# A change to a kernel

A Trainium2 kernel in Tile for eight cores. Each change is traced through the code before it is run; then its result is given, and at the end why.

## The inputs

From the reference program:

~~~python
kernel_name = 'mk_macaron_d1_jaxref_r8_068b1b'
_drawn_inputs = setup_float32
def setup_float32(seed: int=0):
    np.random.seed(seed)
    _w = jnp.asarray
    def _L0_attn_setup():
        import jax, jax.numpy as jnp
        import numpy as np
        HEADS = 16
        PHI = (1.0 + np.sqrt(5.0)) / 2.0
        def phi_bias(L):
            pos = jnp.arange(L, dtype=jnp.float32) * PHI % 1.0
            dist = jnp.abs(pos[:, None] - pos[None, :])
            return jnp.log(jnp.exp(-dist) + 1e-08)
        key = jax.random.key(0)
        k1, k2, k3, k4 = jax.random.split(key, 4)
        B, L, D = (2, 256, 128)
        x = jax.random.normal(k1, (B, L, D), dtype=jnp.float32)
        w_qkv = jax.random.normal(k2, (D, 3 * D), dtype=jnp.float32) * D ** (-0.5)
        w_proj = jax.random.normal(k3, (D, D), dtype=jnp.float32) * D ** (-0.5)
        b_proj = jax.random.normal(k4, (D,), dtype=jnp.float32) * 0.01
        return {'x': x, 'w_qkv': w_qkv, 'w_proj': w_proj, 'b_proj': b_proj}
    _L0_attn_in = _L0_attn_setup()
    def _L0_ffn_setup():
        import jax, jax.numpy as jnp
        import numpy as np
        DIM = 128
        HIDDEN = 512
        E = 8
        B, S = (2, 512)
        key = jax.random.key(0)
        ks = jax.random.split(key, 8)
        sd = 1.0 / np.sqrt(DIM)
        sh = 1.0 / np.sqrt(HIDDEN)
        return {'x': jax.random.normal(ks[0], (B, S, DIM), dtype=jnp.float32), 'router_w': jax.random.uniform(ks[1], (DIM, E), jnp.float32, -sd, sd), 'router_b': jax.random.uniform(ks[2], (E,), jnp.float32, -sd, sd), 'w1': jax.random.uniform(ks[3], (E, DIM, 2 * HIDDEN), jnp.float32, -sd, sd), 'b1': jax.random.uniform(ks[4], (E, 2 * HIDDEN), jnp.float32, -sd, sd), 'w2': jax.random.uniform(ks[5], (E, HIDDEN, DIM), jnp.float32, -sh, sh), 'b2': jax.random.uniform(ks[6], (E, DIM), jnp.float32, -sh, sh)}
    _L0_ffn_in = _L0_ffn_setup()
    _d = {'L0_attn_x': _L0_attn_in['x'], 'L0_attn_w_qkv': _L0_attn_in['w_qkv'], 'L0_attn_w_proj': _L0_attn_in['w_proj'], 'L0_attn_b_proj': _L0_attn_in['b_proj'], 'L0_ffn_router_w': _L0_ffn_in['router_w'], 'L0_ffn_router_b': _L0_ffn_in['router_b'], 'L0_ffn_w1': _L0_ffn_in['w1'], 'L0_ffn_b1': _L0_ffn_in['b1'], 'L0_ffn_w2': _L0_ffn_in['w2'], 'L0_ffn_b2': _L0_ffn_in['b2']}
    _x0 = _d['L0_attn_x']
    _d['L0_attn_x'] = jax.random.normal(jax.random.fold_in(jax.random.key(0), 1), (4, 1024, 128), dtype=_x0.dtype)
    del _x0
    return _d
def setup_float32(seed=0):
    import zlib
    import numpy as np
    out = dict(_drawn_inputs(seed))
    spreads = {}
    factors = {'L0_attn_b_proj': 3.85, 'L0_ffn_b1': 3.219}
    for name, (base, spread) in spreads.items():
        noise = np.random.default_rng([zlib.crc32(name.encode()), seed]).standard_normal(out[name].shape)
        drawn = base * np.exp(spread * noise) if base else spread * noise
        out[name] = jnp.asarray(drawn.astype(out[name].dtype))
    for name, factor in factors.items():
        out[name] = (out[name] * factor).astype(out[name].dtype)
    return out
def setup_inputs():
    return {k: jnp.asarray(v).astype(jnp.bfloat16) for k, v in setup_float32(0).items()}
~~~

## The kernel

This version passes the check below.

~~~python
from contextlib import nullcontext
import numpy as np
import ml_dtypes
import concourse.bass as bass
import concourse.tile as tile
from concourse import mybir
from concourse.replica_groups import get_cc_xor_peer_info
BF = mybir.dt.bfloat16
F16 = mybir.dt.float16
F32 = mybir.dt.float32
I32 = mybir.dt.int32
AF = mybir.ActivationFunctionType
ALU = mybir.AluOpType
AX = mybir.AxisListType
ET = mybir.EngineType
H, DH, D, L, E, HID = 16, 8, 128, 1024, 8, 512
SCALE = DH ** -0.5
EPS = 1e-5
SAFE = 75.0
CAP = 64
G8 = [list(range(8))]
def input_shard_spec():
    return {"L0_attn_x": ("core_a", ("core_b", "hbm"), None)}
def _tables():
    phi = np.float32((1.0 + np.sqrt(5.0)) / 2.0)
    pos = (np.arange(L, dtype=np.float32) * phi) % np.float32(1.0)
    w = np.exp(-np.abs(pos[:, None] - pos[None, :])) + np.float32(1e-8)
    p = np.arange(128)
    tok = [np.concatenate([256 * q + 2 * p + f for f in range(2)]) for q in range(4)]
    mult = np.zeros((4, 128, 8, 256), np.float32)
    qrow = np.zeros((4, 2, 128, 1024), np.float32)
    for q in range(4):
        k = np.concatenate([tok[q ^ j] for j in range(4)])
        for kt in range(8):
            mult[q, :, kt, :] = w[np.ix_(k[128 * kt:128 * kt + 128], tok[q])]
        for f in range(2):
            qrow[q, f] = np.log(w[np.ix_(256 * q + 2 * p + f, k)]) / np.float32(SCALE)
    return mult.reshape(4, 128, 2048).astype(ml_dtypes.bfloat16), qrow
def kernel(tc: tile.TileContext, ins: dict, outs: list) -> None:
    nc = tc.nc
    x_in, out = ins["L0_attn_x"], outs[0]
    rw_in, rb_in = ins["L0_ffn_router_w"], ins["L0_ffn_router_b"]
    w1_in, b1_in, w2_in, b2_in = ins["L0_ffn_w1"], ins["L0_ffn_b1"], ins["L0_ffn_w2"], ins["L0_ffn_b2"]
    wqkv_in, wp_in, bp_in = ins["L0_attn_w_qkv"], ins["L0_attn_w_proj"], ins["L0_attn_b_proj"]
    bf16 = ml_dtypes.bfloat16
    mult_np, qrow_np = _tables()
    hd = np.arange(128)
    misc = np.zeros((128, 185), np.float32)
    misc[:, 0:8] = np.arange(8)
    misc[:, 8] = (hd % 32) == 8
    misc[:, 9:25] = (hd[:, None] // 8) == np.arange(16)[None, :]
    misc[:, 25:153] = (hd[:, None] // 8) == (hd[None, :] // 8)
    misc[:, 153:161] = CAP * np.arange(8)
    misc[:, 161:165] = hd[:, None] + 128 * np.arange(4)[None, :]
    misc[:, 181:185] = (hd[:, None] // 32) == np.arange(4)[None, :]
    consts = np.zeros((128, 920), np.float32)
    consts[:, 0:128] = np.eye(128)
    consts[:, 128:256] = hd[:, None] < hd[None, :]
    consts[0:8, 256:768] = np.arange(512)[None, :] // CAP == np.arange(8)[:, None]
    consts[0:2, 768:896] = np.arange(128)[None, :] // CAP == np.arange(2)[:, None]
    consts[0, 896:912] = CAP * (np.arange(16) % 8)
    consts_d = nc.inline_tensor(consts.astype(bf16), name="consts_d")
    iota_d = nc.inline_tensor(np.tile(np.arange(512, dtype=np.float16), (128, 1)), name="iota_d")
    misc_d = nc.inline_tensor(misc, name="misc_d")
    mult_d = nc.inline_tensor(mult_np, name="mult_d")
    qrow_d = nc.inline_tensor(qrow_np, name="qrow_d")
    quarter = nc.sync.partition_id() % 4
    with (
        tc.sbuf_pool(name="const", bufs=1) as cp,
        tc.sbuf_pool(name="work", bufs=3) as wk,
        tc.sbuf_pool(name="two", bufs=2) as wk2,
        tc.sbuf_pool(name="slow", bufs=1) as sp1,
        tc.sbuf_pool(name="pbp", bufs=8) as ppool,
        tc.psum_pool(name="pbig", bufs=2) as pbig,
        tc.psum_pool(name="pav", bufs=1) as pav,
        tc.psum_pool(name="pmm", bufs=3) as pmm,
    ):
        x_sb = [cp.tile([128, 2, 128], BF, name=f"x_sb{c}") for c in range(2)]
        for c in range(2):
            nc.sync.dma_start(x_sb[c][:], x_in[c, :, :].rearrange("(p f) d -> p f d", f=2))
        con = cp.tile([128, 920], BF, name="con")
        nc.scalar.dma_start(con[:], consts_d[:, :])
        identb, upper, e8, e2 = con[:, 0:128], con[:, 128:256], con[:, 256:768], con[0:2, 768:896]
        baser = con[0:1, 896:920]
        rwb = cp.tile([128, 8], BF, name="rwb")
        nc.scalar.dma_start(rwb[:], rw_in[:, :])
        rbb = cp.tile([128, 8], BF, name="rbb")
        nc.scalar.dma_start(rbb[:], rb_in[:].unsqueeze(0).to_broadcast([128, 8]))
        misc_sb = cp.tile([128, 185], F32, name="misc_sb")
        nc.scalar.dma_start(misc_sb[:], misc_d[:, :])
        iota8, onecol, hsel, blk = misc_sb[:, 0:8], misc_sb[:, 8:9], misc_sb[:, 9:25], misc_sb[:, 25:153]
        base8, pcol, quad = misc_sb[:, 153:161], misc_sb[:, 161:165], misc_sb[:, 181:185]
        iota = cp.tile([128, 512], F16, name="iota")
        nc.scalar.dma_start(iota[:], iota_d[:, :])
        wqkv_sb = cp.tile([128, 384], BF, name="wqkv_sb")
        nc.scalar.dma_start(wqkv_sb[:], wqkv_in[:, :])
        b1_sb = cp.tile([128, 1024], BF, name="b1_sb")
        wz = cp.tile([128, 512], BF, name="wz")
        ones = cp.tile([128, 128], BF, name="ones")
        nc.vector.memset(ones[:], 1.0)
        nc.vector.memset(wz[:], 0.0)
        nc.vector.memset(b1_sb[:], 0.0)
        nc.scalar.dma_start(b1_sb[0:8, :], b1_in[:, :])
        b2_sb = cp.tile([8, 128], BF, name="b2_sb")
        nc.scalar.dma_start(b2_sb[:], b2_in[:, :])
        b2p = cp.tile([2, 512], BF, name="b2p")
        nc.scalar.dma_start(b2p[:].rearrange("j (s d) -> j s d", s=4), b2_in[:, :].rearrange("(s j) d -> j s d", j=2))
        w1_sb = [cp.tile([128, 2, 1024], BF, name=f"w1_sb{i}") for i in range(4)]
        for i in range(4):
            nc.sync.dma_start(w1_sb[i][:], w1_in[2 * i:2 * i + 2, :, :].rearrange("e d f -> d e f"))
        w2_sb = [cp.tile([128, 8, 128], BF, name=f"w2_sb{i}") for i in range(4)]
        for i in range(4):
            nc.sync.dma_start(w2_sb[i][:], w2_in[:, i * 128:(i + 1) * 128, :].rearrange("e p d -> p e d"))
        wp_sb = cp.tile([128, 128], BF, name="wp_sb")
        nc.sync.dma_start(wp_sb[:], wp_in[:, :])
        bpb = cp.tile([128, 128], BF, name="bpb")
        nc.sync.dma_start(bpb[:], bp_in[:].unsqueeze(0).to_broadcast([128, 128]))
        wmul = cp.tile([128, 8, 256], BF, name="wmul")
        nc.sync.dma_start(wmul[:].rearrange("p k q -> p (k q)"),
                          mult_d[bass.ds(quarter, 1), :, :].rearrange("o p k -> (o p) k"))
        negh = cp.tile([128, 2], F32, name="negh")
        nc.vector.memset(negh[:], -0.5)
        zer = cp.tile([1, 512], BF, name="zer")
        nc.vector.memset(zer[:], 0.0)
        wq_pad = cp.tile([128, 2, 16, 32], BF, name="wq_pad")
        nc.vector.memset(wq_pad[:], 0.0)
        v_sb = [cp.tile([128, 8, 16, 9], BF, name=f"v_sb{c}") for c in range(2)]
        fin = [cp.tile([128, 8, 256], BF, name=f"fin{c}") for c in range(2)]
        for c in range(2):
            nc.vector.memset(v_sb[c][:, :, :, 8:9], 1.0)
        identf = cp.tile([128, 128], F32, name="identf")
        nc.vector.tensor_copy(identf[:], identb)
        rwf = cp.tile([128, 8], F32, name="rwf")
        nc.vector.tensor_copy(rwf[:], rwb[:])
        prw = pmm.tile([128, 512], F32, name="prw", tag="mm")
        nc.tensor.matmul(prw[:, 0:8], lhsT=ones[:], rhs=rwb[:], start=True, stop=True)
        rwc = cp.tile([128, 8], F32, name="rwc")
        nc.vector.scalar_tensor_tensor(rwc[:], prw[:, 0:8], -1.0 / D, rwf[:], ALU.mult, ALU.add)
        b2x = cp.tile([8, 128], BF, name="b2x")
        b2y = cp.tile([2, 512], BF, name="b2y")
        flag = cp.tile([128, 1], I32, name="flag")
        wide = [False]
        def bank(tag):
            t = pmm.tile([128, 512], F32, name=tag, tag="mm")
            return t[:, :]
        def pair(tag, big):
            if not (big and wide[0]):
                return bank("pg" + tag), bank("pa" + tag)
            t = pbig.tile([128, 1024], F32, name="ph" + tag, tag="big")
            return t[:, 0:512], t[:, 512:1024]
        def set_wide(on):
            wide[0] = on
        def copy(act, o, i):
            return nc.scalar.copy(o, i) if act else nc.vector.tensor_copy(o, i)
        def warm(n):
            if aux:
                for _ in range(n):
                    nc.tensor.matmul(aux[0][:, 256:512], lhsT=ones[:], rhs=wz[:, 0:256], start=True, stop=True)
        aux = []
        def set_warm(on):
            aux[:] = [pav.tile([128, 512], F32, name="aux", tag="av")] if on else []
        def after(ins):
            return tc.issue_after(ins.ins) if ins is not None else nullcontext()
        def padding(r):
            nc.scalar.activation(b2y[:], b2p[:], AF.Copy, scale=2.0)
            nc.scalar.activation(b2x[:], b2_sb[:], AF.Copy, scale=2.0)
            with after(lastpow[0]):
                nc.gpsimd.tensor_copy(wq_pad[:, :, :, 0:8],
                                      wqkv_sb[:, 0:256].rearrange("p (s h d) -> p s h d", s=2, h=16))
        def bound():
            gp = aux[0]
            with after(ra["mc"]):
                for s_ in range(2):
                    ws = wqkv_sb[:, 128 * s_:128 * s_ + 128]
                    nc.tensor.matmul(gp[:, 128 * s_:128 * s_ + 128], lhsT=ws, rhs=ws, start=True, stop=True)
            gr = cp.tile([128, 2, 128], F32, name="gr")
            nc.scalar.copy(gr[:].rearrange("p s k -> p (s k)"), gp[:, 0:256])
            gm = cp.tile([128, 2, 128], F32, name="gm")
            nc.gpsimd.tensor_tensor(gm[:], gr[:], blk.unsqueeze(1).to_broadcast([128, 2, 128]), ALU.mult)
            yield
            cur = (gm[:, 1, :], gm[:, 0, :])
            big = cp.tile([128, 2], F32, name="bigb")
            for lv in range(3):
                nc.tensor.matmul(gp[:, 0:128], lhsT=cur[1], rhs=cur[0], start=True, stop=True)
                nc.tensor.matmul(gp[:, 128:256], lhsT=cur[0], rhs=cur[1], start=True, stop=True)
                nx = cp.tile([128, 256], F32, name=f"gx{lv}")
                nc.scalar.copy(nx[:], gp[:, 0:256])
                yield
                if lv == 1:
                    nr, nx = nx, cp.tile([128, 256], F32, name="gxc")
                    nc.gpsimd.tensor_scalar(nx[:], nr[:], 1e4, -1e4, ALU.min, ALU.max)
                    ab = cp.tile([128, 128], F32, name="gab")
                    nc.gpsimd.tensor_tensor(ab[:], nx[:, 0:128], nx[:, 0:128], ALU.mult)
                    nc.vector.tensor_reduce(big[:, 0:1], ab[:], AX.X, ALU.max)
                    yield
                cur = (nx[:, 0:128], nx[:, 128:256])
            tr = cp.tile([128, 128], F32, name="gtr")
            nc.gpsimd.tensor_tensor(tr[:], cur[0], cur[1], ALU.mult)
            gs = cp.tile([128, 1], F32, name="gs")
            nc.vector.tensor_reduce(gs[:], tr[:], AX.X, ALU.add)
            yield
            nc.tensor.matmul(gp[:, 0:16], lhsT=gs[:].to_broadcast([128, 128]), rhs=hsel, start=True, stop=True)
            nc.tensor.matmul(gp[:, 128:256], lhsT=big[:, 0:1].to_broadcast([128, 128]), rhs=identf[:],
                             start=True, stop=True)
            fm = cp.tile([128, 2], F32, name="gfm")
            nc.vector.tensor_reduce(fm[:, 0:1], gp[:, 0:16], AX.X, ALU.max)
            nc.vector.tensor_reduce(fm[:, 1:2], gp[:, 128:256], AX.X, ALU.max)
            ok = cp.tile([128, 2], F32, name="gok")
            nc.vector.tensor_scalar(ok[:, 0:1], fm[:, 0:1], (SAFE / (1.01 * 128 * SCALE)) ** 16, None, ALU.is_le)
            nc.vector.tensor_scalar(ok[:, 1:2], fm[:, 1:2], 1e6, None, ALU.is_le)
            safe = cp.tile([128, 1], F32, name="safe")
            nc.vector.tensor_tensor(safe[:], ok[:, 0:1], ok[:, 1:2], ALU.mult)
            nc.vector.tensor_scalar(flag[:], safe[:], 0.5, None, ALU.is_lt)
            yield
        def load_flag(t, engines):
            return nc.values_load(t[0:1, 0:1], engines=engines, min_val=0, max_val=1,
                                  skip_runtime_bounds_check_because="the flag is the result of a comparison")
        lastpow = [None]
        lastmm = [None]
        def ln_stats(xv, tag, first=None):
            st = wk.tile([128, 2, 6], F32, name="st_" + tag, tag="st")
            mv = wk.tile([128, 2, 2], F32, name="mv_" + tag, tag="mv")
            with after(first):
                for i in range(2):
                    nc.vector.bn_stats(st[:, i, :], xv[:, i, :])
            for i in range(2):
                nc.vector.bn_aggr(mv[:, i, :], st[:, i, :])
            ve = wk.tile([128, 2], F32, name="ve_" + tag, tag="ve")
            nc.vector.tensor_scalar(ve[:], mv[:, :, 1], EPS, None, ALU.add)
            rs = wk.tile([128, 2], F32, name="rs_" + tag, tag="rs")
            lastpow[0] = nc.gpsimd.tensor_tensor(rs[:], ve[:], negh[:], ALU.pow)
            return mv, rs
        def turn(xv, tag, act):
            pt = pmm.tile([128, 1024], BF, name=f"pt_{tag}", tag="mm")
            for i in range(2):
                nc.tensor.transpose(pt[:, i * 128:(i + 1) * 128], xv[:, i, :], identb)
            xT = wk.tile([128, 256], F32, name=f"xT_{tag}", tag="xT")
            copy(act, xT[:], pt[:, 0:256])
            return xT
        def route(xv, turned, tag, r, lone):
            mv, rs = ln_stats(xv, tag, r.get("first"))
            xnb = wk.tile([128, 2, 128], BF, name=f"xnb_{tag}", tag="xnb")
            def normed(eng):
                for i in range(2):
                    r["cb"] = eng.tensor_scalar(xnb[:, i, :], xv[:, i, :], mv[:, i, 0:1], rs[:, i:i + 1],
                                                ALU.subtract, ALU.mult)
            if not lone:
                normed(nc.gpsimd)
            xT = turned()
            pl = bank(f"pl_{tag}")
            for i in range(2):
                ml = nc.tensor.matmul(pl[:, 8 * i:8 * i + 8], lhsT=xT[:, i * 128:(i + 1) * 128], rhs=rwc[:],
                                      start=True, stop=True)
            if lone:
                with after(ml):
                    warm(lone)
            yield
            lg = wk.tile([128, 2, 8], F32, name=f"lg_{tag}", tag="lg")
            for i in range(2):
                nc.vector.scalar_tensor_tensor(lg[:, i, :], pl[:, 8 * i:8 * i + 8], rs[:, i:i + 1], rbb[:],
                                               ALU.mult, ALU.add)
            yield
            mx = wk.tile([128, 2, 8], F32, name=f"mx_{tag}", tag="mx")
            ix = wk.tile([128, 2, 8], mybir.dt.uint32, name=f"ix_{tag}", tag="ix")
            for i in range(2):
                nc.vector.max(mx[:, i, :], lg[:, i, :])
            for i in range(2):
                nc.vector.max_index(ix[:, i, :], mx[:, i, :], lg[:, i, :])
            mk = wk.tile([128, 2, 8], F32, name=f"mk_{tag}", tag="mk")
            mkb = wk.tile([128, 2, 8], BF, name=f"mkb_{tag}", tag="mkb")
            for t in (mkb, mk):
                mo = nc.vector.tensor_tensor(t[:], iota8.unsqueeze(1).to_broadcast([128, 2, 8]),
                                        ix[:, :, 0:1].to_broadcast([128, 2, 8]), ALU.is_equal)
            if lone:
                with after(mo):
                    normed(nc.vector)
            yield
            pc = bank(f"pc_{tag}")
            nc.tensor.matmul(pc[:, 0:24], lhsT=ones[0:1, :], rhs=baser, start=True, stop=False, skip_group_check=True)
            for lo, w, i in ((0, upper, 0), (8, upper, 1), (8, ones[:], 0), (16, ones[:], 0), (16, ones[:], 1)):
                r["mc"] = nc.tensor.matmul(pc[:, lo:lo + 8], lhsT=w, rhs=mkb[:, i, :], start=False, stop=True,
                                           skip_group_check=True)
            if lone:
                with after(r["mc"]):
                    warm(4)
            pm = wk.tile([128, 2, 8], F32, name=f"pm_{tag}", tag="pm")
            nc.vector.tensor_tensor(pm[:], pc[:, 0:16].rearrange("p (n e) -> p n e", e=8), mk[:], ALU.mult)
            slot = wk.tile([128, 2], F32, name=f"slot_{tag}", tag="slot")
            nc.vector.tensor_reduce(slot[:], pm[:], AX.X, ALU.add)
            yield
            pp = wk.tile([128, 2, 512], BF, name=f"pp_{tag}", tag="pp")
            for i in range(2):
                nc.vector.tensor_scalar(pp[:, i, :], iota[:], slot[:, i:i + 1], None, ALU.is_equal)
            cm = wk.tile([128, 1], F32, name=f"cm_{tag}", tag="cm")
            nc.vector.tensor_reduce(cm[:], pc[:, 16:24], AX.X, ALU.max)
            ov = cp.tile([128, 1], I32, name=f"ov_{tag}")
            nc.vector.tensor_scalar(ov[:], cm[:], CAP + 0.5, None, ALU.is_gt)
            r.update(xnb=xnb, mk=mk, slot=slot, pp=pp, ov=ov)
            yield
        def ffn(r, xv, dst, tag, act):
            px = bank(f"px_{tag}")
            for i in range(2):
                nc.tensor.matmul(px, lhsT=r["xnb"][:, i, :], rhs=r["pp"][:, i, :], start=i == 0, stop=i == 1)
            xs = wk2.tile([128, 512], BF, name=f"xs_{tag}", tag="xs")
            copy(act, xs[:], px)
            yield
            pT = wk2.tile([128, 4, 256], BF, name=f"pT_{tag}", tag="pT")
            uT = wk2.tile([128, 4, 512], BF, name=f"uT_{tag}", tag="uT")
            yield
            for hc in range(4):
                if hc == 1:
                    sr = bank(f"sr_{tag}")
                    with after(mh):
                        for i in range(2):
                            nc.tensor.matmul(sr[:, 128 * i:128 * i + 128],
                                             lhsT=r["slot"][:, i:i + 1].to_broadcast([128, 128]), rhs=identf[:],
                                             start=True, stop=True)
                    srs = wk2.tile([128, 256], F16, name=f"srs_{tag}", tag="srs")
                    nc.vector.tensor_copy(srs[:], sr[:, 0:256])
                pg, pa = pair(f"_{tag}{hc}", hc != 2)
                for s_ in (1, 0):
                    cs = slice(512 * s_ + 128 * hc, 512 * s_ + 128 * hc + 128)
                    ph = pg if s_ else pa
                    nc.tensor.matmul(ph, lhsT=b1_sb[:, cs], rhs=e8, start=True, stop=True)
                    for e in range(8):
                        mh = nc.tensor.matmul(ph[:, CAP * e:CAP * e + CAP], lhsT=w1_sb[e // 2][:, e % 2, cs],
                                         rhs=xs[:, CAP * e:CAP * e + CAP], start=False, stop=True,
                                         skip_group_check=True)
                        if e == 3:
                            yield
                    if s_:
                        th = wk.tile([128, 512], BF, name=f"th_{tag}{hc}", tag="th")
                        nc.scalar.activation(th[:], pg, AF.Tanh, scale=0.5)
                    else:
                        nc.vector.scalar_tensor_tensor(uT[:, hc, :], th[:], 1.0, pa, ALU.add, ALU.mult)
                        for s2 in ((), (0, 1), (2,), (3,))[hc]:
                            nc.vector.tensor_scalar(pT[:, s2, :], srs[:], pcol[:, s2:s2 + 1], None, ALU.is_equal)
                    yield
            py = bank(f"py_{tag}")
            nc.tensor.matmul(py, lhsT=e2, rhs=b2y[:], start=True, stop=True)
            yield
            for hc in range(4):
                for s_ in range(4):
                    for j in range(2):
                        e = 2 * s_ + j
                        nc.tensor.matmul(py[64 * j:64 * j + 64, 128 * s_:128 * s_ + 128],
                                         lhsT=uT[:, hc, CAP * e:CAP * e + CAP], rhs=w2_sb[hc][:, e, :],
                                         start=False, stop=True, tile_position=(0, 64 * j), skip_group_check=True)
                if hc % 2:
                    yield
            ys = wk2.tile([128, 512], BF, name=f"ys_{tag}", tag="ys")
            copy(act, ys[:], py)
            yield
            po = bank(f"po_{tag}")
            for i in range(2):
                for s_ in range(4):
                    lastmm[0] = nc.tensor.matmul(
                        po[:, 128 * i:128 * i + 128], lhsT=pT[:, s_, 128 * i:128 * i + 128],
                        rhs=ys[:, 128 * s_:128 * s_ + 128], start=s_ == 0, stop=s_ == 3)
            nc.vector.scalar_tensor_tensor(dst[:], po[:, 0:256].rearrange("p (n d) -> p n d", n=2), 0.25, xv[:],
                                           ALU.mult, ALU.add)
            yield
        def dense(r, xv, dst, tag):
            xnb, mk = r["xnb"], r["mk"]
            for i in range(2):
                dg = sp1.tile([128, 8, 128], BF, name=f"dg_{tag}{i}", tag="dg")
                for e in range(8):
                    nc.vector.tensor_scalar(dg[:, e, :], identb, mk[:, i, e:e + 1], None, ALU.mult)
                xm = sp1.tile([128, 1024], BF, name=f"xm_{tag}{i}", tag="xm")
                for q in range(2):
                    px = pmm.tile([128, 512], F32, name=f"dpx_{tag}{i}{q}", tag="mm")
                    nc.tensor.matmul(px[:], lhsT=xnb[:, i, :],
                                     rhs=dg[:, 4 * q:4 * q + 4, :].rearrange("p e t -> p (e t)"),
                                     start=True, stop=True)
                    nc.vector.tensor_copy(xm[:, 512 * q:512 * q + 512], px[:])
                pm = pmm.tile([128, 512], F32, name=f"dpm_{tag}{i}", tag="mm")
                nc.tensor.transpose(pm[0:8, 0:128], mk[:, i, :], identf[:])
                mkT = sp1.tile([8, 128], BF, name=f"mkT_{tag}{i}", tag="mkT")
                nc.vector.tensor_copy(mkT[:], pm[0:8, 0:128])
                th = wk.tile([128, 512], BF, name=f"dth_{tag}{i}", tag="th")
                u = sp1.tile([128, 512], BF, name=f"u_{tag}{i}", tag="u")
                for q in (1, 0):
                    hs = slice(512 * q, 512 * q + 512)
                    ph = pmm.tile([128, 512], F32, name=f"dph_{tag}{i}{q}", tag="mm")
                    nc.tensor.matmul(ph[:], lhsT=mkT[:], rhs=b1_sb[0:8, hs], start=True, stop=False)
                    for e in range(8):
                        nc.tensor.matmul(ph[:], lhsT=xm[:, 128 * e:128 * e + 128],
                                         rhs=w1_sb[e // 2][:, e % 2, hs], start=False, stop=e == 7)
                    if q:
                        nc.scalar.activation(th[:], ph[:], AF.Tanh, scale=0.5)
                    else:
                        nc.vector.scalar_tensor_tensor(u[:], th[:], 1.0, ph[:], ALU.add, ALU.mult)
                pu = pmm.tile([128, 1024], BF, name=f"dpu_{tag}{i}", tag="mm")
                for hc in range(4):
                    nc.tensor.transpose(pu[:, hc * 128:(hc + 1) * 128], u[:, hc * 128:(hc + 1) * 128], identb)
                uT = sp1.tile([128, 512], BF, name=f"duT_{tag}{i}", tag="duT")
                nc.vector.tensor_copy(uT[:], pu[:, 0:512])
                ym = sp1.tile([128, 1024], BF, name=f"ym_{tag}{i}", tag="ym")
                for q in range(2):
                    py = pmm.tile([128, 512], F32, name=f"dpy_{tag}{i}{q}", tag="mm")
                    for hc in range(4):
                        nc.tensor.matmul(py[:], lhsT=uT[:, hc * 128:(hc + 1) * 128],
                                         rhs=w2_sb[hc][:, 4 * q:4 * q + 4, :].rearrange("p e d -> p (e d)"),
                                         start=hc == 0, stop=hc == 3)
                    nc.vector.tensor_copy(ym[:, 512 * q:512 * q + 512], py[:])
                po = pmm.tile([128, 512], F32, name=f"dpo_{tag}{i}", tag="mm")
                nc.tensor.matmul(po[:, 0:128], lhsT=mkT[:], rhs=b2x[:], start=True, stop=False)
                for e in range(8):
                    nc.tensor.matmul(po[:, 0:128], lhsT=dg[:, e, :], rhs=ym[:, 128 * e:128 * e + 128],
                                     start=False, stop=e == 7)
                nc.vector.scalar_tensor_tensor(dst[:, i, :], po[:, 0:128], 0.25, xv[:, i, :], ALU.mult, ALU.add)
        def spill(r, xv, dst, tag):
            full = load_flag(r["ov"], [ET.PE, ET.DVE, ET.Activation])
            with tc.If(full > 0):
                dense(r, xv, dst, tag)
        x1 = [cp.tile([128, 2, 128], F32, name=f"x1_{c}") for c in range(2)]
        x1b = [cp.tile([128, 2, 128], F32, name=f"x1b{c}") for c in range(2)]
        xkT = [cp.tile([128, 256], BF, name=f"xkT{c}") for c in range(2)]
        peer = [cp.tile([128, 3, 256], BF, name=f"peer{c}") for c in range(2)]
        qm = [cp.tile([128, 2, 4, 2, 256], BF, name=f"qm{c}") for c in range(2)]
        kT = [cp.tile([128, 4, 1024], BF, name=f"kT{c}") for c in range(2)]
        def source(c, kp):
            return peer[c][:, kp - 1, :] if kp else xkT[c][:]
        def heads(c, kp, s_, act, g2s=(0, 1)):
            for g2 in g2s:
                pk = bank(f"pk{c}{kp}{s_}{g2}")
                for g in range(2):
                    lw = wq_pad[:, s_, 8 * g2 + 4 * g:8 * g2 + 4 * g + 4, :].rearrange("p h d -> p (h d)")
                    nc.tensor.matmul(pk[:, 256 * g:256 * g + 256], lhsT=lw, rhs=source(c, kp), start=True, stop=True)
                src = pk.rearrange("p (g q) -> p g q", g=2)
                a = act if act is not None else g2 == 0
                if s_ == 0:
                    qs = wk.tile([128, 2, 256], BF, name=f"qs{c}{g2}", tag="qs")
                    copy(a, qs[:], src)
                    for j in range(4):
                        nc.vector.tensor_scalar(qm[c][:, g2, j, :, :], qs[:], quad[:, j:j + 1], None, ALU.mult)
                else:
                    o = kT[c][:, 2 * g2:2 * g2 + 2, 256 * kp:256 * kp + 256]
                    if a:
                        nc.scalar.activation(o, src, AF.Identity, bias=onecol)
                    else:
                        nc.vector.tensor_scalar(o, src, onecol, None, ALU.add)
                yield
        def values(c, kp, act):
            pv = bank(f"pv{c}{kp}")
            for f in range(2):
                nc.tensor.matmul(pv[:, f * 128:(f + 1) * 128], lhsT=source(c, kp)[:, f * 128:(f + 1) * 128],
                                 rhs=wqkv_sb[:, 256:384], start=True, stop=True)
            copy(act, v_sb[c][:, 2 * kp:2 * kp + 2, :, 0:8],
                 pv[:, 0:256].rearrange("p (f h d) -> p f h d", f=2, h=16))
            yield
        def exchange(c):
            mv, rs = ln_stats(x1[c], f"m{c}")
            pw = lastpow[0]
            if aux:
                with after(lastmm[0]):
                    warm(16)
            yield
            xn2 = wk.tile([128, 2, 128], BF, name=f"xn2_{c}", tag="xn2")
            for f in range(2):
                nc.vector.tensor_scalar(xn2[:, f, :], x1[c][:, f, :], mv[:, f, 0:1], rs[:, f:f + 1],
                                        ALU.subtract, ALU.mult)
            yield
            pk = pmm.tile([128, 1024], BF, name=f"pkx{c}", tag="mm")
            for f in range(2):
                nc.tensor.transpose(pk[:, f * 128:(f + 1) * 128], xn2[:, f, :], identb)
            nc.vector.tensor_copy(xkT[c][:], pk[:, 0:256])
            with tc.collective(replica_groups=G8, shared_outs=[peer[c][:]], sems=1, stream=f"kv{c}") as cc:
                (recv,) = cc.sems
                inc = 0
                for arm in tc.SwitchCoreId([ET.Pool]):
                    inc = 0
                    for j in (1, 2, 3):
                        pi = get_cc_xor_peer_info(arm.logical, j, node_id_4=arm.node_id_4)
                        cc.remote_dma(peer[c][:, j - 1, :], xkT[c][:], remote_sem=recv, pid=pi.peer_pid,
                                      routing_id=pi.peer_routing_id, dma_engine_mask=pi.peer_dma_mask)
                        inc += bin(pi.peer_dma_mask).count("1")
                cc.wait_inc(recv, inc, acquire=[peer[c][:]])
            with after(pw):
                for f in range(2):
                    nc.gpsimd.tensor_tensor(x1b[c][:, f, :], x1[c][:, f, :], bpb[:], ALU.add)
                nc.gpsimd.memset(fin[c][:], 0.0)
            yield
        def true_max(c):
            for f in range(2):
                bq = sp1.tile([128, 1024], F32, name=f"bq{c}{f}", tag="bq")
                nc.sync.dma_start(bq[:], qrow_d[bass.ds(quarter, 1), f, :, :].rearrange("o p k -> (o p) k"))
                mp = sp1.tile([128, 16, 32], BF, name=f"mp{c}{f}", tag="mp")
                nc.vector.memset(mp[:], 0.0)
                ms = sp1.tile([128, 16], F32, name=f"ms{c}{f}", tag="ms")
                for h in range(16):
                    g, r = h // 4, 32 * (h % 4)
                    sj = sp1.tile([128, 1024], F32, name=f"sj{c}{f}{h}", tag="sj")
                    for i in range(2):
                        sx = pmm.tile([128, 512], F32, name=f"sx{c}{f}{h}{i}", tag="mm")
                        nc.tensor.matmul(sx[:], lhsT=qm[c][r:r + 32, g // 2, h % 4, g % 2, 128 * f:128 * f + 128],
                                         rhs=kT[c][r:r + 32, g, 512 * i:512 * i + 512], start=True, stop=True,
                                         tile_position=(r, 0))
                        nc.vector.tensor_tensor(sj[:, 512 * i:512 * i + 512], sx[:], bq[:, 512 * i:512 * i + 512],
                                                ALU.add)
                    nc.vector.tensor_reduce(ms[:, h:h + 1], sj[:], AX.X, ALU.max)
                nc.vector.tensor_scalar(mp[:, :, 8], ms[:], -1.0, None, ALU.mult)
                for g in range(4):
                    pz = pmm.tile([128, 1024], BF, name=f"pz{c}{f}{g}", tag="mm")
                    nc.tensor.transpose(pz[:, 0:128], mp[:, 4 * g:4 * g + 4, :].rearrange("p h d -> p (h d)"), identb)
                    for j in range(4):
                        rw, fs = slice(32 * j, 32 * j + 32), slice(128 * f, 128 * f + 128)
                        qv = qm[c][rw, g // 2, j, g % 2, fs]
                        nc.vector.tensor_tensor(qv, qv, pz[rw, 0:128], ALU.add)
        def guard(c):
            unsafe = load_flag(flag, [ET.PE, ET.DVE, ET.SP, ET.Activation])
            with tc.If(unsafe > 0):
                for kp in (1, 2, 3):
                    drain(heads(c, kp, 1, False))
                true_max(c)
        def zero_av(c):
            po = pav.tile([128, 512], F32, name=f"poa{c}", tag="av")
            nc.tensor.matmul(po[:, 0:288], lhsT=zer[:, 0:128], rhs=zer[:, 0:288], start=True, stop=False,
                             skip_group_check=True)
            return po
        def attention(c, po):
            def av(kp, g, pbs):
                for j in range(4):
                    h = 4 * g + j
                    for k2 in range(2):
                        for f in range(2):
                            o = 144 * f + 9 * h
                            nc.tensor.matmul(po[:, o:o + 9], lhsT=pbs[j // 2][:, k2, j % 2, 128 * f:128 * f + 128],
                                             rhs=v_sb[c][:, 2 * kp + k2, h, :], start=False,
                                             stop=kp == 3 and k2 == 1, skip_group_check=True)
            pend = []
            for kp in range(4):
                for g in range(4):
                    pbs = []
                    for hp in range(2):
                        t = f"{c}{kp}{g}{hp}"
                        sc = pbig.tile([128, 2, 2, 256], F32, name="sc" + t, tag="big")
                        for k2 in range(2):
                            ks = slice(256 * kp + 128 * k2, 256 * kp + 128 * k2 + 128)
                            nc.tensor.matmul(sc[:, k2, :, :], lhsT=kT[c][:, g, ks],
                                             rhs=qm[c][:, g // 2, 2 * hp:2 * hp + 2, g % 2, :], start=True, stop=True)
                        pb = ppool.tile([128, 2, 2, 256], BF, name="pb" + t, tag="pb")
                        nc.scalar.activation(pb[:], sc[:], AF.Exp, scale=SCALE)
                        nc.vector.tensor_tensor(
                            pb[:], pb[:], wmul[:, 2 * kp:2 * kp + 2, :].unsqueeze(2).to_broadcast([128, 2, 2, 256]),
                            ALU.mult)
                        pbs.append(pb)
                        if hp and pend:
                            av(*pend.pop(0))
                        if hp:
                            pend.append((kp, g, pbs))
                        yield
            for p in pend:
                av(*p)
            yield
        x2 = [cp.tile([128, 2, 128], F32, name=f"x2_{c}") for c in range(2)]
        x3 = [cp.tile([128, 2, 128], BF, name=f"x3_{c}") for c in range(2)]
        x2T = [None, None]
        def project(c, po, act):
            pq = bank(f"pq{c}")
            nc.tensor.matmul(pq[:, 0:256], lhsT=zer[:, 0:128], rhs=zer[:, 0:256], start=True, stop=False,
                             skip_group_check=True)
            for i in range(2):
                nc.tensor.matmul(pq[:, 128 * i:128 * i + 128], lhsT=x1b[c][:, i, :], rhs=identf[:], start=False,
                                 stop=False, skip_group_check=True)
            pov = po[:, 0:288].rearrange("p (f h d) -> p f h d", f=2, h=16)
            rd = wk.tile([128, 2, 16], F32, name=f"rd{c}", tag="rd")
            nc.vector.reciprocal(rd[:], pov[:, :, :, 8])
            an = wk.tile([128, 2, 128], BF, name=f"an{c}", tag="an")
            nc.vector.tensor_tensor(an[:].rearrange("p f (h d) -> p f h d", h=16), pov[:, :, :, 0:8],
                                    rd[:].unsqueeze(3).to_broadcast([128, 2, 16, 8]), ALU.mult)
            yield
            pa2 = pmm.tile([128, 1024], BF, name=f"pa2{c}", tag="mm")
            for i in range(2):
                nc.tensor.transpose(pa2[:, 128 * i:128 * i + 128], an[:, i, :], identb)
            anT = wk.tile([128, 256], BF, name=f"anT{c}", tag="anT")
            nc.vector.tensor_copy(anT[:], pa2[:, 0:256])
            yield
            nc.tensor.matmul(pq[:, 0:256], lhsT=wp_sb[:], rhs=anT[:], start=False, stop=True, skip_group_check=True)
            x2T[c] = wk.tile([128, 256], F32, name=f"x2T{c}", tag="xT")
            nc.scalar.copy(x2T[c][:], pq[:, 0:256])
            pp_ = bank(f"ppr{c}")
            for i in range(2):
                nc.tensor.matmul(pp_[:, 128 * i:128 * i + 128], lhsT=anT[:, 128 * i:128 * i + 128], rhs=wp_sb[:],
                                 start=True, stop=True)
            nc.vector.tensor_tensor(x2[c][:], pp_[:, 0:256].rearrange("p (n d) -> p n d", n=2), x1b[c][:], ALU.add)
            yield
        ov = out[:, :, :].rearrange("(g c) (q p f) d -> c p g q (f d)", g=2, q=4, f=2)
        def gather(c):
            with tc.collective(replica_groups=G8, shared_outs=[fin[c][:]], sems=1, stream=f"fin{c}") as cc:
                (recv,) = cc.sems
                for arm in tc.SwitchCoreId([ET.Pool]):
                    rank = arm.logical % 8
                    if rank:
                        pi = get_cc_xor_peer_info(arm.logical, rank, node_id_4=arm.node_id_4)
                        cc.remote_dma(fin[c][:, rank, :], x3[c][:].rearrange("p f d -> p (f d)"), remote_sem=recv,
                                      pid=pi.peer_pid, routing_id=pi.peer_routing_id, dma_engine_mask=pi.peer_dma_mask)
                    else:
                        inc = 0
                        cc.wait_entry_barrier(synchronizes=[fin[c][:]])
                        for r in range(1, 8):
                            src = get_cc_xor_peer_info(arm.logical ^ r, r, node_id_4=arm.node_id_4)
                            inc += bin(src.peer_dma_mask).count("1")
                        cc.wait_inc(recv, inc, acquire=[fin[c][:]])
            nc.scalar.dma_start(ov[c, :, 0, 0, :], x3[c][:].rearrange("p f d -> p (f d)"))
            nc.sync.dma_start(ov[c, :, 0, 1:4, :], fin[c][:, 1:4, :])
            nc.scalar.dma_start(ov[c, :, 1, :, :], fin[c][:, 4:8, :])
        def drain(gen):
            for _ in gen:
                pass
        def urgent(gen):
            while True:
                with tc.high_priority():
                    if next(gen, 0) == 0:
                        return
                yield
        def chain(*gens):
            for gen in gens:
                yield from gen
        def both(*gens):
            gens = list(gens)
            while gens:
                for gen in list(gens):
                    if next(gen, 0) == 0:
                        gens.remove(gen)
                yield
        def merge(main, filler, n, steps=None):
            acc = 0.0
            while steps is None or steps > 0:
                if next(main, 0) == 0:
                    return
                steps = None if steps is None else steps - 1
                acc += n
                while acc >= 1:
                    next(filler, None)
                    acc -= 1
        def do(fn, *args):
            fn(*args)
            yield
        def own(c):
            for g2 in range(2):
                yield from heads(c, 0, 0, True, (g2,))
                yield from heads(c, 0, 1, True, (g2,))
        def keys_values(c, kps, act):
            for kp in kps:
                yield from heads(c, kp, 1, act)
                yield from values(c, kp, True)
        def second():
            yield from route(x_sb[1], lambda: turn(x_sb[1], "a1", True), "a1", rb, 0)
        def late(c, tag, r, lone):
            yield from route(x2[c], lambda: x2T[c], tag, r, lone)
        ra, rb, r2a, r2b = {}, {}, {}, {}
        set_wide(True)
        set_warm(True)
        warm(12)
        drain(route(x_sb[0], lambda: turn(x_sb[0], "a0", False), "a0", ra, 8))
        padding(ra)
        rtb = second()
        ffb = ffn(rb, x_sb[1], x1[1], "a1", True)
        merge(ffn(ra, x_sb[0], x1[0], "a0", True), both(bound(), rtb), 0.5)
        drain(rtb)
        spill(ra, x_sb[0], x1[0], "a0")
        merge(exchange(0), ffb, 2)
        drain(own(0))
        guard(0)
        set_wide(False)
        set_warm(False)
        po = zero_av(0)
        att = attention(0, po)
        fb = chain(values(0, 0, True), keys_values(0, (1,), None), ffb, do(spill, rb, x_sb[1], x1[1], "a1"), keys_values(0, (2,), None),
                   exchange(1), keys_values(0, (3,), None), own(1), do(guard, 1), values(1, 0, True), keys_values(1, (1, 2, 3), None))
        merge(att, fb, 1.5)
        drain(fb)
        pr = project(0, po, False)
        next(pr)
        po = zero_av(1)
        att = attention(1, po)
        fa = chain(pr, late(0, "b0", r2a, 0), ffn(r2a, x2[0], x3[0], "b0", False))
        merge(att, fa, 1.4, 7)
        merge(att, fa, 0.9, 25)
        drain(fa)
        spill(r2a, x2[0], x3[0], "b0")
        drain(att)
        set_wide(True)
        last = project(1, po, True)
        next(last)
        set_warm(True)
        drain(last)
        drain(late(1, "b1", r2b, 14))
        gather(0)
        drain(ffn(r2b, x2[1], x3[1], "b1", True))
        spill(r2b, x2[1], x3[1], "b1")
        gather(1)
~~~

## The check

Each version is built for the chip and then run in the instruction-level simulator with its race detector on. The run must end, and the outputs must be finite and agree with the reference within bounds. A version can fail by a data race, a semaphore race, a deadlock, NaN or inf, wrong values, a read of memory that it has not written, or a refusal by the build. The simulator fills memory that was never written with NaN and refuses most reads of bytes that still belong to an earlier tile. Tile gives a tile its slot at its first write; tiles of one tag take their slots in the order in which the code first writes them, while other ready work may be reordered; a deadlock over slots is found when the kernel is built.

## Change 1, to the kernel above

~~~diff
--- before.py
+++ after.py
@@ -70,7 +70,7 @@
         tc.sbuf_pool(name="work", bufs=3) as wk,
         tc.sbuf_pool(name="two", bufs=2) as wk2,
         tc.sbuf_pool(name="slow", bufs=1) as sp1,
-        tc.sbuf_pool(name="pbp", bufs=8) as ppool,
+        tc.sbuf_pool(name="pbp", bufs=12) as ppool,
         tc.psum_pool(name="pbig", bufs=2) as pbig,
         tc.psum_pool(name="pav", bufs=1) as pav,
         tc.psum_pool(name="pmm", bufs=3) as pmm,
@@ -535,17 +535,27 @@
                     for hp in range(2):
                         t = f"{c}{kp}{g}{hp}"
                         sc = pbig.tile([128, 2, 2, 256], F32, name="sc" + t, tag="big")
-                        for k2 in range(2):
-                            ks = slice(256 * kp + 128 * k2, 256 * kp + 128 * k2 + 128)
-                            nc.tensor.matmul(sc[:, k2, :, :], lhsT=kT[c][:, g, ks],
-                                             rhs=qm[c][:, g // 2, 2 * hp:2 * hp + 2, g % 2, :], start=True, stop=True)
                         pb = ppool.tile([128, 2, 2, 256], BF, name="pb" + t, tag="pb")
+                        if hp:
+                            for k2, j in ((0, 0), (1, 1), (1, 0), (0, 1)):
+                                r, ks = 64 + 32 * j, 256 * kp + 128 * k2
+                                nc.tensor.matmul(sc[:, j, k2, :], lhsT=kT[c][r:r + 32, g, ks:ks + 128],
+                                                 rhs=qm[c][r:r + 32, g // 2, 2 + j, g % 2, :], start=True, stop=True,
+                                                 tile_position=(r, 0))
+                            pv = pb[:].rearrange("p j k q -> p k j q")
+                        else:
+                            for k2 in range(2):
+                                ks = 256 * kp + 128 * k2
+                                nc.tensor.matmul(sc[:, k2, :, :], lhsT=kT[c][:, g, ks:ks + 128],
+                                                 rhs=qm[c][:, g // 2, 0:2, g % 2, :], start=True, stop=True)
+                            pv = pb[:]
                         nc.scalar.activation(pb[:], sc[:], AF.Exp, scale=SCALE)
-                        nc.vector.tensor_tensor(
-                            pb[:], pb[:], wmul[:, 2 * kp:2 * kp + 2, :].unsqueeze(2).to_broadcast([128, 2, 2, 256]),
-                            ALU.mult)
+                        wm = wmul[:, 2 * kp:2 * kp + 2, :].unsqueeze(1 if hp else 2).to_broadcast([128, 2, 2, 256])
+                        slow = hp == 0 and g % 2 == 0 and (c, kp) != (1, 3)
+                        (nc.gpsimd if slow else nc.vector).tensor_tensor(pb[:], pb[:], wm, ALU.mult)
+                        pb = pv
                         pbs.append(pb)
-                        if hp and pend:
+                        if hp and len(pend) > 1:
                             av(*pend.pop(0))
                         if hp:
                             pend.append((kp, g, pbs))
@@ -667,17 +677,19 @@
         set_warm(False)
         po = zero_av(0)
         att = attention(0, po)
-        fb = chain(values(0, 0, True), keys_values(0, (1,), None), ffb, do(spill, rb, x_sb[1], x1[1], "a1"), keys_values(0, (2,), None),
-                   exchange(1), keys_values(0, (3,), None), own(1), do(guard, 1), values(1, 0, True), keys_values(1, (1, 2, 3), None))
-        merge(att, fb, 1.5)
+        fb = chain(values(0, 0, True), keys_values(0, (1,), False), ffb, do(spill, rb, x_sb[1], x1[1], "a1"), keys_values(0, (2,), False),
+                   exchange(1), keys_values(0, (3,), False), own(1), do(guard, 1), values(1, 0, True),
+                   keys_values(1, (1,), False))
+        merge(att, fb, 1.4)
         drain(fb)
         pr = project(0, po, False)
         next(pr)
         po = zero_av(1)
         att = attention(1, po)
-        fa = chain(pr, late(0, "b0", r2a, 0), ffn(r2a, x2[0], x3[0], "b0", False))
-        merge(att, fa, 1.4, 7)
-        merge(att, fa, 0.9, 25)
+        fa = chain(pr, keys_values(1, (2,), False), late(0, "b0", r2a, 0), keys_values(1, (3,), False),
+                   ffn(r2a, x2[0], x3[0], "b0", False))
+        merge(att, fa, 1.5, 8)
+        merge(att, fa, 1, 24)
         drain(fa)
         spill(r2a, x2[0], x3[0], "b0")
         drain(att)
~~~

### Trace

1. The diff, in order.
 - `pbp` bufs 8 -> 12: tag `pb`, 2 KiB per slot per partition, SBUF grows 8 KiB.
 - Attention, `hp == 1`: four K=32 matmuls with `tile_position=(r, 0)` write `sc[:, j, k2, :]`. `pb` is then laid out (j, k, q) and handed on as a permuted view.
 - Attention, `hp == 0`: same matmuls as before, written out.
 - The `wmul` product moves to GpSimd when `slow`, with `unsqueeze(1)` for `hp == 1`.
 - `av` is delayed: `len(pend) > 1`.
 - `fb`: `act` becomes False for keys, `keys_values(1, (2, 3))` leaves, and the ratio goes 1.5 -> 1.4.
 - `fa` gains `keys_values(1, (2,))` and `(3,)`. Its ratios become 1.5 for 8 steps and 1 for 24.

2. Space. In bytes per partition, the `const` pool is near 108,000, of which `w1` 16384, `qm` 16384, `kT` 16384, `w2` 8192 and `fin` 8192. `work` is about 25,000, `two` about 17,500, `slow` about 17,700 and `pbp` 24,576. The sum is near 193,000 against roughly 208 KiB usable. It fits with margin.

3. Do the two row tiles meet in one PSUM bank? `sc` is [128,2,2,256] F32, two banks, and dim 1 is the bank. The order (0,0),(1,1),(1,0),(0,1) sends r=64 to bank 0 and r=96 to bank 1 only. The Trainium skill's PSUM page warns of different row tiles in one bank. Here each bank has a single row tile, so there is no meeting. The two start=True writes in one bank use disjoint halves and nothing accumulates, so clearing the bits loses nothing.

4. Values for `hp == 1`. `qm[:, g2, j]` is `qs` times `quad[:, j]`, nonzero only on partitions 32j to 32j+31. Heads 2 and 3 live at 64 and 96, and `r = 64 + 32 * j` with index `2 + j` picks exactly those rows. Both operands start at r. The ones row (hd % 32 == 8) sits inside each 32-row block. The contraction is the same.

5. Layout. Exp copies (j, k, q) as it stands, and `wm` becomes [128, 1->2, 2, 256], which broadcasts over j. The view "p k j q" makes `pbs[1][:, k2, j % 2, ...]` read the right 128 contiguous elements. For `hp == 0` the order (k, j, q) and `unsqueeze(2)` are unchanged.

6. GpSimd product. `pb` and `wmul` are both SBUF bf16, with no PSUM operand. The reader is PE, ordered by a Tile semaphore. Can it hang behind `cc.wait_inc` of `exchange(1)`? The remote DMAs are issued on Pool before that wait, and no peer's send needs a product that follows it. Pool is only held up.

7. `pb` slots. Each g fills two. At step 6 `av` for g=0 is issued with g=0, 1, 2 filled, six slots. Twelve slots never force a first write to wait on an `av` coded later.

8. Next, coverage of `kT` and `v_sb` in code order. Tile draws dependencies from the order in which instructions are traced, so a key block must be written by a filler step before the attention step that reads it. Filler numbering for `fb`:
 - `exchange(0)` has 3 yields, so `merge(exchange(0), ffb, 2)` uses 6 steps of `ffb`.
 - `ffn` has 2 + 16 + 1 + 2 + 1 + 1 = 23 yields, leaving 17.
 - `values(0,0)` #1; `heads(0,1)` #2, #3; `values(0,1)` #4; `ffb` #5 to #21; `do(spill)` #22; `heads(0,2)` g2=0 #23, g2=1 #24; `values(0,2)` #25; `exchange(1)` #26 to #28; `heads(0,3)` #29, #30; `values(0,3)` #31; `own(1)` #32 to #35; guard #36; `values(1,0)` #37; `kv(1,1)` #38 to #40.

9. The attention step t runs kp = (t-1)//8, and after t steps floor(1.4 t) fillers have run.
 - First block change: step 9 reads kp=1, after 11 fillers; #2 and #3 are done.
 - Middle: step 17 reads kp=2, g=0, hp=0, after 16 * 1.4 = 22.4, hence 22 fillers. The write is #23. At the old ratio 24 had run, covering #23 and #24 exactly.
 - Later: step 25 reads kp=3, after 33 fillers; #30 is done.
 Rounding of `acc` cannot matter at step 16, since .4 is far from a whole number.

10. Does some other line write `kT[0][:, 0, 512:640]` before step 17? `own(0)` writes columns 0 to 255. `kv(0,1)` writes 256 to 511. `guard(0)` writes kp 1, 2, 3, but only inside `tc.If(unsafe > 0)`, an overflow guard that the passing kernel recomputes fillers around; with ordinary weights the branch is presumably skipped. Nothing memsets `kT`. The bytes have never been written, and `kT` is in a bufs=1 pool with its own name, so no older tile lies there.

11. Consequence: step 17's `lhsT=kT[c][:, g, ks:ks + 128]` for k2=0 and k2=1 reads columns 512 to 767 of group 0 before #23, which comes just after as a write-after-read. All 128 rows are fill, NaN in the simulator. Even with a masked `rhs`, NaN times zero is NaN.

12. Remaining places, `fa`. `pr` has 2 steps left (#1, #2); `kv(1,2)` #3 to #5; `late` has 5 yields, #6 to #10; `kv(1,3)` #11 to #13. After 8 steps 12 fillers have run, and after 16, 20. kp=2 at step 17 and kp=3 at step 25 are covered. `values(0,2)` #25 precedes the first `av` of kp=2, popped at step 22 after 29 fillers.

13. Weighing. The row tiling, the layout, the GpSimd product, the slots and the second merge all hold. One fault remains, and it is certain on every schedule since it is fixed in traced order: in `merge(att, fb, 1.4)` the scores of core-local batch 0, kp=2, g=0, hp=0 read keys that filler #23 has yet to write. The forecast is a failure by a read of never-written memory.

Verdict before the run: it reads memory that it has not written, or goes out of bounds (chance of passing: 4 in 100).

### Result

The version read memory that it had not written, or went out of bounds.

~~~text
concourse.bass_interp.WorkerFailure: Worker process crashed during simulation: 1 (exit code 1), 2 (exit code 1), 3 (exit code 1), 4 (exit code 1), 5 (exit code 1), 6 (exit code 1), 7 (exit code 1), 8 (exit code 1)
Worker 1 raised RuntimeError: Attempt to read data for sbuf tensor kT0_202 (id: 53) accessed memory that's uninitialized
(The other workers' errors are in this exception's `raised`, and on stderr.)
~~~

## Trying a fix

Step 9 found this fault: the unwritten `kT0` in the message is `kT[0]`, read by attention step 17 before filler #23. The repair must supply that filler first; `merge(att, fb, 1.4)` alone delays it, so its ratio is the place, and all other change lines stay.

~~~diff
--- before.py
+++ after.py
@@ -681,5 +681,5 @@
                    exchange(1), keys_values(0, (3,), False), own(1), do(guard, 1), values(1, 0, True),
                    keys_values(1, (1,), False))
-        merge(att, fb, 1.4)
+        merge(att, fb, 1.5)
         drain(fb)
         pr = project(0, po, False)
~~~

At 1.5, 24 fillers precede step 17, so #23 and #24 have written both halves of the kp=2 keys; 12 precede step 9 and 36 precede step 25. Values #25 and #31 still precede their delayed `av` calls, and `fa` is untouched. No tile or slot is added. The remaining risk is a fault in the row tiling or the GpSimd product that the stopped run hid. Chance of passing: 88 in 100.

The patched version passed the check.

The run confirms that all 24 fillers counted before step 17 suffice, and that row tiling, the GpSimd product and the delayed `av` pass together; none was tested alone, nor was the patched version run on a chip. The patch cures the fault, since the keys are written before they are read. It gives up only the ratio 1.4. Moving `keys_values(0, (2,), False)` ahead of `do(spill, ...)` would cover the step by count (not run).

## Why change 1 failed

Tile draws dependencies in traced order, so in straight code outside `tile_critical` a write of a tile's bytes traced after a read of them is ordered behind it and cannot supply its bytes. Before the change, ratio 1.5 ran 24 fillers by step 17, against a first write at the same #23. A chip would be harmed too: with these inputs the matmuls would use leftover SBUF bytes and give wrong scores.

The trace in hindsight. The forecast was right. Step 9 decided it; the counts of steps 8, 9 and 12 recount correctly, and the patched version bears them out.

Step 6 is false in "Pool is only held up". `cc.wait_inc` by default executes nothing and holds no engine; its `acquire=` delays later reads and writes of `peer[c]`.

Step 2's "`work` is about 25,000" is too high: the tags of that pool sum to about 7,740 bytes, times 3 is about 23,200. The total is near 191,000 and still fits.

Step 10 guessed that the guard branch is "presumably skipped". The failing run settles that, since a taken branch would have written the kp=2 keys.

To carry over. When a change alters the ratio or the chain of interleaved generators under Tile, recount for each block the filler number that writes it against the fillers run before the step that first reads it. A margin of one filler is lost by a small change of ratio.
